# A change to a kernel

A Trainium2 kernel in raw Bass. Each change is traced through the code before it is run; then its result is given, and at the end why.

## The inputs

From the reference program:

~~~python
kernel_name = 'mk_flamingo_gated_d1_seqx_r4_fe80a8'
~~~

The reference program's inputs, by name, type and shape:

~~~text
x: float32 [32, 112, 256]
ctx_1024: float32 [32, 375, 256]
mask_BxS2_bk0: bool [32, 375]
g_xattn: float32 [1]
g_ffn: float32 [1]
L0_xattn_kv_gate: float32 []
L0_xattn_gamma_media: float32 [256]
L0_xattn_beta_media: float32 [256]
L0_xattn_gamma_lat: float32 [256]
L0_xattn_beta_lat: float32 [256]
L0_xattn_Wq: float32 [256, 512]
L0_xattn_Wk: float32 [256, 512]
L0_xattn_Wv: float32 [256, 512]
L0_xattn_Wout: float32 [512, 256]
L0_ffn_conf_w: float32 [8, 256]
L0_ffn_conf_b: float32 [8]
L0_ffn_gate_w: float32 [8, 1024, 256]
L0_ffn_up_w: float32 [8, 1024, 256]
L0_ffn_down_w: float32 [8, 256, 1024]
L0_ffn_wealth: float32 [8]
~~~

## The kernel

This version passes the check below. Parts that the changes do not touch are left out, as marked.

~~~python
from contextlib import ExitStack
import concourse.bass as bass
from concourse import mybir
F32 = mybir.dt.float32
F32R = mybir.dt.float32r
F16 = mybir.dt.float16
I32 = mybir.dt.int32
U8 = mybir.dt.uint8
ALU = mybir.AluOpType
ACT = mybir.ActivationFunctionType
AX = mybir.AxisListType
P = 128
B, S, D = 32, 112, 256
SC = 375
CJ, CP = 3, 125
KD = D // P
H, DH = 8, 64
INNER = H * DH
MB = INNER // P
NK = SC + S + 1
QC = NK
TC = NK + S
KC = 4
KR = NK // KC
E, I = 8, 1024
IB = I // P
SCALE = DH ** -0.5
EPS = 1e-5
NEG = -1e30
PQ, PZ, PK, PV_, NPIECE = 0, 2, 4, 4 + MB, 4 + MB + KC
PRO = 2 + NPIECE
QB = MB // 2
SLOT_PIECES = {0: [PQ, PQ + 1], 2: [PK, PK + 1], 3: [PK + 2], 4: [PK + 3, PV_], 5: [PV_ + 1], 6: [PV_ + 2], 7: [PV_ + 3]}
SLOTS = 3
LN_MAX = D ** 0.5
TOP = 2.0 ** 14
P_TOP = 2.0 ** 12
TOK = B * S
PAIRS = B // 2
PADT = -(-(2 * S + P - 1) // P)
CAP = TOK + PADT * P - 2 * S
NT = (2 * TOK + E * (P - 1)) // P
XROWS = E * CAP + P
XW = D + 2
WCOL = 3 * KD * I
WG, WU, WD = 0, KD * I, 2 * KD * I
WPB = B // E
WCH = WCOL // WPB
AHEAD = 4
assert AHEAD * P * E <= 2 * (TOK - 2 * S)
WLD, WAHEAD = 8, 2
ORDER = (0, 2, 3, 1, 4, 5, 6, 7)
RCHAIN = 26
CHOOSE_AT = {2: (2, 2, 1), 3: (2, 2, 1), 4: (2, 1, 1)}
def build(nc, x, ctxt, mask, scal, lnw, wqkv, wout, confw, confbw, wffn, out):
    xs = nc.dram_tensor("routed_rows", (XROWS, XW), F32).ap()
    wsp = nc.dram_tensor("split_experts", (E, P, 2, WCOL), F32).ap()
    ctx = ExitStack()
    with ctx:
        def sem(name):
            return ctx.enter_context(nc.semaphore(name))
        def sb(name, shape, dt, stack=ctx):
            return stack.enter_context(nc.sbuf_tensor(name, shape, dt))
        def psum(name, shape, stack):
            return stack.enter_context(nc.psum_tensor(name, shape, F32))
# ... lines 66 to 71 left out
        before = sb("before", [1, E, E], F32)
# ... lines 73 to 127 left out
        zT = sb("zT", [P, KD, TC], F32, pa)
        wr = sb("wr", [P, 4, KD * INNER], F32, pa)
        wparts = sb("wparts", [P, 2, WCH], F32R, pa)
        kT[1] = sb("kT1", [P, 2, MB, NK], F16, pa)
# ... lines 132 to 156 left out
        bn = sb("bn", [P, 4, 6], F32, pa)
# ... lines 158 to 161 left out
        z = sb("z", [P, 4, D], F32, pa)
        ms = [sb(f"ms{i}", [S, NK], F32, pa) for i in range(2)]
        nmax = [sb(f"nmax{i}", [S, H], F32, pa) for i in range(2)]
        pr = [sb(f"pr{i}", [S, NK], F32, pa) for i in range(2)]
        rsum = [sb(f"rsum{i}", [S, H], F32, pa) for i in range(2)]
        pT = [sb(f"pT{i}", [KR, 2, KC, P], F16, pa) for i in range(2)]
        rinv = sb("rinv", [S, H], F32, pa)
        ao = sb("ao", [S, INNER], F32, pa)
        aoT = sb("aoT", [P, 2, MB, S], F16, pa)
        bn1 = sb("bn1", [S, 6], F32, pa)
        mv1 = sb("mv1", [S, 2], F32, pa)
        rs1 = sb("rs1", [S, 2], F32, pa)
        z2 = [sb(f"z2_{i}", [S, D], F32, pa) for i in range(2)]
        z2T = sb("z2T", [P, KD, S], F32, pa)
        wstage = wr[:, :, :].rearrange("p a c -> p (a c)")[:, 0:WCH]
        wsq = ws[:, :, :, :].rearrange("p h i c -> p (h i c)").bitcast(F32).rearrange("p (i c) -> p i c", i=4)
        pp = ExitStack()
        simP = [psum(f"simP{i}", [P, 512], pp) for i in range(2)]
        ptP = [psum(f"ptP{i}", [P, KC, P], pp) for i in range(2)]
        oP = psum("oP", [P, INNER], pp)
        fP = [psum(f"fP{i}", [P, 512], pp) for i in range(2)]
        tP = psum("tP", [P, 512], pp)
        aoT_P = tP[:, 0:MB * S].rearrange("p (m s) -> p m s", m=MB)
        y_P = tP[0:S, 0:D]
        z2T_P = tP[:, D:D + KD * S].rearrange("p (k s) -> p k s", k=KD)
        lg_P = tP[0:S, 480:480 + E]
        rank_P = ptP[1][0:S, 0, S:P]
        tot_P = ptP[1][0:S, 1, S:S + E]
        pp.close()
        pa.close()
        pb = ExitStack()
        W2 = sb("W2", [P, SLOTS, 2, WCOL], F32R, pb)
        xT = [sb(f"xT{i}", [P, 2, KD, P], F32R, pb) for i in range(2)]
        sg = [sb(f"sg{i}", [P, 512], F32, pb) for i in range(2)]
        act_h = [sb(f"act_h{i}", [P, 512], F32, pb) for i in range(2)]
        aT = [[sb(f"aT{t}{i}", [P, 2, IB // 2, P], F32R, pb) for i in range(2)] for t in range(2)]
        ysb = [sb(f"ysb{i}", [P, D], F32, pb) for i in range(2)]
        ppb = ExitStack()
        gP = [psum(f"gP{i}", [P, 512], ppb) for i in range(2)]
        uP = [psum(f"uP{i}", [P, 512], ppb) for i in range(2)]
        aP = [psum(f"aP{i}", [P, IB // 2, P], ppb) for i in range(2)]
        xP = psum("xP", [P, KD, P], ppb)
        yP = psum("yP", [P, D], ppb)
        ppb.close()
        pb.close()
        s_carry = sem("s_carry")
        s_wld, s_cld, s_const, s_ident, s_pad0 = sem("s_wld"), sem("s_cld"), sem("s_const"), sem("s_ident"), sem("s_pad0")
        s_squares, s_lnkv, s_bound, s_small, s_sch, s_fit = sem("s_squares"), sem("s_lnkv"), sem("s_bound"), sem("s_small"), sem("s_sch"), sem("s_fit")
        s_wsplit, s_wready, s_gate, s_dconst = sem("s_wsplit"), sem("s_wready"), sem("s_gate"), sem("s_dconst")
        s_xc = [sem(f"s_xc{i}") for i in range(2)]
        s_mask = [sem(f"s_mask{i}") for i in range(2)]
        s_xres = [sem(f"s_xres{i}") for i in range(2)]
        s_x1st = [sem(f"s_x1st{i}") for i in range(2)]
        s_bn, s_mv, s_rch, s_rstd, s_z = sem("s_bn"), sem("s_mv"), sem("s_rch"), sem("s_rstd"), sem("s_z")
        s_piece, s_phi, s_plo = sem("s_piece"), sem("s_phi"), sem("s_plo")
        s_zhi, s_zsplit, s_madd = sem("s_zhi"), sem("s_zsplit"), sem("s_madd")
        s_sim, s_max, s_exp, s_pt = sem("s_sim"), sem("s_max"), sem("s_exp"), sem("s_pt")
        s_pthi, s_ptlo, s_pv = sem("s_pthi"), sem("s_ptlo"), sem("s_pv")
        s_rinv, s_ao, s_aot, s_aohi, s_aolo, s_y, s_x1 = [sem(n) for n in (
            "s_rinv", "s_ao", "s_aot", "s_aohi", "s_aolo", "s_y", "s_x1")]
        s_bn1, s_mv1, s_rch1, s_rs1, s_z2, s_z2t, s_z2c, s_logit, s_lg = [sem(n) for n in (
            "s_bn1", "s_mv1", "s_rch1", "s_rs1", "s_z2", "s_z2t", "s_z2c", "s_logit", "s_lg")]
        s_rexp, s_route, s_oh, s_gexp, s_rank, s_slots, s_zcopy, s_scat = [sem(n) for n in (
            "s_rexp", "s_route", "s_oh", "s_gexp", "s_rank", "s_slots", "s_zcopy", "s_scat")]
        s_wst, s_whi, s_wlo, s_wput = sem("s_wst"), sem("s_whi"), sem("s_wlo"), sem("s_wput")
        s_order, s_padr, s_tab, s_tabch, s_padw = [sem(n) for n in ("s_order", "s_padr", "s_tab", "s_tabch", "s_padw")]
        s_wld2 = [sem(f"s_wld2_{i}") for i in range(WAHEAD)]
        s_xt = [sem(f"s_xt{i}") for i in range(4)]
        s_xtp, s_xthi, s_xtlo, s_gu, s_silu, s_act = [sem(n) for n in (
            "s_xtp", "s_xthi", "s_xtlo", "s_gu", "s_silu", "s_act")]
        s_at, s_athi, s_atlo, s_down, s_yw, s_add = [sem(n) for n in (
            "s_at", "s_athi", "s_atlo", "s_down", "s_yw", "s_add")]
        def need(eng, semaphore, count):
            if not isinstance(count, int) or count > 0:
                eng.wait_ge(semaphore, count)
        def apart(eng):
            eng.sem_inc(s_carry, 1)
        def holds(b, lo, hi):
            return lo <= b <= hi if isinstance(b, int) else True
        def seq(b, n):
            if isinstance(b, int) and b > B - 3 and n >= PK:
                n -= KD
            return b * NPIECE + (PRO + n)
        def zseq(b, k):
            return k if isinstance(b, int) and b == 0 else seq(b - 2, PZ + k)
        block = ctx.enter_context(nc.Block())
        @block.sync
        def _(sp):
            def load_rows(b, p):
                need(sp, s_z, b - 1)
                apart(sp)
                bb = bass.ds(b, 1)
                sp.dma_start(xc[p][:, :, :], ctxt[bb, :, :].rearrange("a (p j) d -> (a p) j d", j=CJ)).then_inc(s_xc[p], 16)
                sp.dma_start(xl[p][:, :], x[bb, :, :].rearrange("a s d -> (a s) d")).then_inc(s_xc[p], 16)
            def load_mask(b, p):
                need(sp, s_madd, b - 1)
                apart(sp)
                sp.dma_start(mraw[p][:, :], mask[bass.ds(b, 1), :].to_broadcast([S, SC])).then_inc(s_mask[p], 16)
            def load_residual(b, p):
                need(sp, s_x1, b - 1)
                apart(sp)
                sp.dma_start(xres[p][:, :], x[bass.ds(b, 1), :, :].rearrange("a s d -> (a s) d")).then_inc(s_xres[p], 16)
            def store_x1(b, p):
                sp.wait_ge(s_x1, b + 1)
                apart(sp)
                sp.dma_start(out[bass.ds(b * S, S), :], x1[p][:, :]).then_inc(s_x1st[p], 16)
            def stage_weights(e, q):
                sp.wait_ge(s_wready, 2)
                need(sp, s_wlo, e * WPB + q)
                apart(sp)
                sp.dma_start(wstage, wffn[bass.ds(e, 1), :, q * WCH:(q + 1) * WCH].rearrange("a p c -> (a p) c")).then_inc(s_wst, 16)
            def put_weights(e, q):
                sp.wait_ge(s_wlo, e * WPB + q + 1)
                apart(sp)
                sp.dma_start(wsp[bass.ds(e, 1), :, :, q * WCH:(q + 1) * WCH].rearrange("a p h c -> (a p) h c"),
                             wparts[:, :, :].bitcast(F32)).then_inc(s_wput, 16)
# ... lines 278 to 334 left out
        def _(pool):
            nc.gpsimd.memset(ident[:, :], 0.0).then_inc(s_ident, 1)
            nc.gpsimd.memset(ones[:, :], 1.0).then_inc(s_ident, 1)
            nc.gpsimd.memset(minus_half[:, :], -0.5)
            for i in range(2):
# ... lines 340 to 346 left out
            nc.gpsimd.memset(counts[:, :], 0.0)
            nc.gpsimd.memset(padrows[:, :], 0.0).then_inc(s_ident, 1)
            nc.gpsimd.iota(iot[:, :], pattern=[[1, 64]], base=0, channel_multiplier=1)
            nc.gpsimd.iota(iot2[:, 0, :, :], pattern=[[1, E], [0, E]], base=0, channel_multiplier=0)
            nc.gpsimd.iota(iot2[:, 1, :, :], pattern=[[0, E], [1, E]], base=0, channel_multiplier=0).then_inc(s_ident, 1)
            pool.wait_ge(s_ident, 4)
            nc.gpsimd.affine_select(out=ident[:, :], in_=ident[:, :], compare_op=ALU.not_equal, fill=1.0,
                                    base=0, pattern=[[-1, P]], channel_multiplier=1)
            nc.gpsimd.affine_select(out=earlier[:, :], in_=ones[0:S, 0:S], compare_op=ALU.is_gt, fill=0.0,
                                    base=0, pattern=[[1, S]], channel_multiplier=-1).then_inc(s_const, 1)
            pool.wait_ge(s_dconst, 1)
            pool.dma_start(xs[E * CAP:E * CAP + P, :], padrows[:, :]).then_inc(s_pad0, 16)
            pool.dma_start(out[TOK:TOK + P, :], padrows[:, 0:D]).then_inc(s_pad0, 16)
            def rstd(b):
                chain = [0]
                def link(ins):
                    chain[0] += 1
                    ins.then_inc(s_rch, 1)
                    pool.wait_ge(s_rch, b * 7 + chain[0])
                    apart(pool)
                pool.wait_ge(s_mv, b + 1)
                need(pool, s_z, b)
                apart(pool)
                link(nc.gpsimd.tensor_scalar(rs_t[:, :], mv[:, :, 1], EPS, None, ALU.add))
                link(nc.gpsimd.tensor_tensor(rs[:, :], rs_t[:, :], minus_half[:, 0:4], ALU.pow))
                lat = rs[:, 3:4]
                link(nc.gpsimd.tensor_tensor(rs_t[:, 0:1], mv[:, 3, 1:2], lat, ALU.mult))
                link(nc.gpsimd.tensor_scalar(rs_t[:, 1:2], rs_t[:, 0:1], lat, EPS, ALU.mult, ALU.add))
                link(nc.gpsimd.tensor_tensor(rs_t[:, 2:3], rs_t[:, 1:2], minus_half[:, 0:1], ALU.pow))
                link(nc.gpsimd.tensor_tensor(lat, lat, rs_t[:, 2:3], ALU.mult))
                link(nc.gpsimd.tensor_tensor(shift[:, :], mv[:, :, 0], rs[:, :], ALU.mult))
                nc.gpsimd.tensor_scalar(shift[:, :], shift[:, :], -1.0, None, ALU.mult).then_inc(s_rstd, 1)
            def rows_lo(b, p):
                pool.wait_ge(s_zhi, b + 1)
                apart(pool)
                nc.gpsimd.tensor_tensor(zTs[p][:, 1, :, :], zT[:, :, :], zTs[p][:, 0, :, :], ALU.subtract).then_inc(s_zsplit, 1)
            def mask_bias(b, p):
                pool.wait_ge(s_mask[p], load_count(b, p, 16))
                need(pool, s_max, H * (b - 1))
                apart(pool)
                nc.gpsimd.tensor_scalar(madd[p][:, 0:SC].rearrange("q (j r) -> q j r", j=CJ),
                                        mraw[p][:, :].rearrange("q (r j) -> q j r", j=CJ),
                                        NEG, None, ALU.mult).then_inc(s_madd, 1)
# ... lines 390 to 402 left out
                apart(pool)
                nc.gpsimd.tensor_tensor(wparts[:, 1, :], wstage, wparts[:, 0, :].bitcast(F32), ALU.subtract).then_inc(s_wlo, 1)
            def scatter(pair):
                pool.wait_ge(s_slots, pair + 1)
                pool.wait_ge(s_zcopy, pair * 2 + 2)
                if isinstance(pair, int) and pair == PAIRS - 1:
                    pool.wait_ge(s_padw, 16 * E)
                    for t in range(AHEAD):
                        pool.wait_ge(s_xt[t], 16)
                apart(pool)
                for p in range(2):
                    for c in range(2):
                        pool.indirect_dma_start(xs[:, :], bass.IndirectOffsetOnAxis(ap=slot_i[:, c, p:p + 1], axis=0),
                                                zrow[:, p, c, :], None).then_inc(s_scat, 16)
            def load_count(b, p, step):
                return (b // 2 + 1) * step if isinstance(b, int) else (b - p) * (step // 2) + step
            def load_tile(t, k):
                early = isinstance(t, int) and t < AHEAD
                row = pool.value_load(first_i[0:1, t:t + 1] if early else t_row_i[0:1, t:t + 1] if isinstance(t, int) else t_row_i[0:1, bass.ds(t, 1)],
                                      min_val=0, max_val=E * CAP)
                pool.dma_start(xt[k][:, :], xs[bass.ds(row, P), :]).then_inc(s_xt[k], 16)
            def body(b, p, j=None):
                if isinstance(b, int) and B - 2 <= b < B:
                    split_weights(b)
                if holds(b, 0, B - 2):
                    mask_bias(b + 1, 1 - p)
                if holds(b, 0, B - 3):
                    rows_lo(b + 2, p)
                if holds(b, 0, B - 4):
                    rstd(b + 3)
                if holds(b, 1, B):
                    rstd1(b - 1)
                if isinstance(b, int) and b == B:
                    pool.wait_ge(s_order, 1)
                    pool.wait_ge(s_padw, 16 * E)
                    pool.wait_ge(s_scat, 64 * (PAIRS - 1))
                    for t in range(AHEAD):
                        load_tile(t, t)
                if p == 1 and holds(b, 3, B + 1):
                    scatter((b - 3) // 2 if isinstance(b, int) else j - 1)
                if holds(b, 0, B - 3):
                    need(pool, s_z2, b)
                    split_weights(b)
            rstd(0)
            pool.wait_ge(s_sch, 3)
            nc.gpsimd.tensor_tensor(small[:, :], bound[:, :], minus_half[:, 0:5], ALU.pow).then_inc(s_small, 1)
            mask_bias(0, 0)
            rows_lo(0, 0)
            rstd(1)
            rows_lo(1, 1)
            rstd(2)
            body(0, 0)
            body(1, 1)
            with pool.Fori(1, PAIRS - 2) as j:
                body(j * 2, 0, j)
                body(j * 2 + 1, 1, j)
            for b in range(B - 4, B + 2):
                body(b, b % 2)
            def add_tile(t, k):
                pool.wait_ge(s_yw, t + 1)
                apart(pool)
                pool.indirect_dma_start(out[:, :], bass.IndirectOffsetOnAxis(ap=xt[k][:, D:D + 1].bitcast(I32), axis=0),
                                        ysb[k % 2][:, :], None, compute_op=ALU.add).then_inc(s_add, 16)
            def step(t, k):
                if holds(t, 2, NT):
                    pool.wait_ge(s_add, t * 16 - 16)
                    apart(pool)
                if holds(t, AHEAD - 2, NT - 3):
                    load_tile(t + 2, (k + 2) % 4)
                if holds(t, 1, NT):
                    add_tile(t - 1, (k - 1) % 4)
            pool.wait_ge(s_tab, 1)
            pool.wait_ge(s_scat, 64 * PAIRS)
            pool.wait_ge(s_pad0, 32)
            pool.wait_ge(s_x1st[0], 16 * PAIRS)
            pool.wait_ge(s_x1st[1], 16 * PAIRS)
            for t in range(3):
                step(t, t % 4)
            with pool.Fori(0, 14) as j:
                for k in range(4):
                    step(j * 4 + (3 + k), (3 + k) % 4)
            for t in range(59, NT + 1):
                step(t, t % 4)
            pool.wait_ge(s_add, 16 * NT)
        @block.scalar
        def _(act):
            for i in range(3):
                act.dma_start(wr[:, i, :], wqkv[i, :, :]).then_inc(s_wld, 16)
            act.dma_start(wr[:, 3, :], wout[:, :]).then_inc(s_wld, 16)
            act.dma_start(scal_sb[:, :], scal[0:1, :].to_broadcast([P, 3])).then_inc(s_cld, 16)
            act.dma_start(lnv[:, :, :], lnw[:, :, :]).then_inc(s_cld, 16)
            act.dma_start(confT[:, :, :], confw[:, :, :]).then_inc(s_cld, 16)
            act.dma_start(confb[:, :, :].rearrange("p a e -> p (a e)"), confbw[0:1, :].to_broadcast([S, 2 * E])).then_inc(s_cld, 16)
            act.wait_ge(s_cld, 64)
            nc.scalar.activation(gates[:, :], scal_sb[:, 0:2], ACT.Tanh).then_inc(s_gate, 1)
            act.wait_ge(s_lnkv, 1)
            nc.scalar.activation(lnsq[:, 0:2, :], lnv[:, 0:4:2, :], ACT.Square, scale=LN_MAX, accum_out=sq[:, 4:5])
            nc.scalar.activation(lnsq[:, 2:4, :], lnv[:, 1:4:2, :], ACT.Square, accum_out=sq[:, 5:6])
            nc.scalar.activation(lnsq[:, 4, :], lnkv[:, 0, :], ACT.Square, scale=LN_MAX, accum_out=sq[:, 6:7])
            nc.scalar.activation(lnsq[:, 5, :], lnkv[:, 1, :], ACT.Square, accum_out=sq[:, 7:8])
            act.wait_ge(s_wld, 64)
            for i in range(4):
                last = nc.scalar.activation(wsq[:, i, :], wr[:, i, :], ACT.Square, accum_out=sq[:, i:i + 1])
            last.then_inc(s_squares, 1)
            def weights_hi(i):
                act.wait_ge(s_fit, 1)
                nc.scalar.activation(ws[:, 0, i, :], wr[:, i, :], ACT.Copy, scale=fit[:, i:i + 1]).then_inc(s_wsplit, 1)
            def norm_rows(b, p, part):
                if part == 0:
                    act.wait_ge(s_rstd, b + 1)
                    need(act, s_piece, 0 if isinstance(b, int) and b == 0 else zseq(b - 1, KD - 1) + 1)
                    for i in range(2):
                        nc.scalar.activation(z[0:CP, i, :], xc[p][:, i, :], ACT.Identity, bias=shift[0:CP, i:i + 1], scale=rs[0:CP, i:i + 1])
                else:
                    nc.scalar.activation(z[0:CP, 2, :], xc[p][:, 2, :], ACT.Identity, bias=shift[0:CP, 2:3], scale=rs[0:CP, 2:3])
                    nc.scalar.activation(z[0:S, 3, :], xl[p][:, :], ACT.Identity, bias=shift[0:S, 3:4], scale=rs[0:S, 3:4]).then_inc(s_z, 1)
            def rows_out(b):
                need(act, s_zsplit, b)
                if isinstance(b, int) and b == 0:
                    act.wait_ge(s_fit, 2)
                for k in range(KD):
                    act.wait_ge(s_piece, zseq(b, k) + 1)
                    nc.scalar.activation(zT[:, k, 0:SC], fP[k][:, 0:SC], ACT.Identity,
                                         bias=lnv[:, 1, k:k + 1], scale=lnv[:, 0, k:k + 1]).then_inc(s_phi, 1)
            def rows_hi(b, p):
                act.wait_ge(s_plo, zseq(b, KD - 1) + 1)
                nc.scalar.activation(zTs[p][:, 0, :, :], zT[:, :, :], ACT.Copy).then_inc(s_zhi, 1)
            def piece_hi(b, p, n):
                act.wait_ge(s_piece, seq(b - 1, n) + 1)
                src = fP[n % 2]
                if n < PZ:
                    o, i = qT[p][:, 0, n * QB:(n + 1) * QB, 0:S], src[:, 0:QB * S].rearrange("p (m s) -> p m s", m=QB)
                elif n < PV_:
                    o, i = kT[p][:, 0, n - PK, :], src[:, 0:NK]
                else:
                    o, i = v[p][:, 0, n - PV_, :], src[0:KR, 0:INNER]
                nc.scalar.activation(o, i, ACT.Copy, scale=1.0 / TOP).then_inc(s_phi, 1)
            def exps(b, p, h):
                n = b * H + h
                act.wait_ge(s_max, n + 1)
                need(act, s_pt, n - 1)
                nc.scalar.activation(pr[h % 2][:, :], ms[h % 2][:, :], ACT.Exp, bias=nmax[p][:, h:h + 1], scale=-1.0,
                                     accum_out=rsum[p][:, h:h + 1]).then_inc(s_exp, 1)
            def probs_hi(b, h):
                n = b * H + h
                act.wait_ge(s_pt, n + 1)
                need(act, s_pv, n - 1)
                nc.scalar.activation(pT[h % 2][:, 0, :, 0:S], ptP[h % 2][0:KR, :, 0:S], ACT.Copy, scale=P_TOP).then_inc(s_pthi, 1)
            def heads_out_hi(b):
                act.wait_ge(s_aot, b + 1)
                nc.scalar.activation(aoT[:, 0, :, :], aoT_P, ACT.Copy, scale=1.0 / P_TOP).then_inc(s_aohi, 1)
            def norm2_out(b):
                act.wait_ge(s_z2t, b + 1)
                nc.scalar.activation(z2T[:, :, :], z2T_P, ACT.Copy).then_inc(s_z2c, 1)
            def copy_rows(b, p, pair):
                act.wait_ge(s_z2, b + 1)
                need(act, s_scat, pair * 64)
                nc.scalar.activation(zrow[:, p, 0, 0:D], z2[p][:, :], ACT.Copy)
                nc.scalar.activation(zrow[:, p, 1, 0:D], z2[p][:, :], ACT.Copy).then_inc(s_zcopy, 1)
            def route_exps(pair):
                act.wait_ge(s_lg, pair * 2 + 2)
                nc.scalar.activation(ex[:, :, :], lg[:, :, :], ACT.Exp, scale=-1.0).then_inc(s_rexp, 1)
            def route_gap(pair):
                act.wait_ge(s_oh, pair + 1)
                nc.scalar.activation(gexp[:, :], gap[:, :], ACT.Exp).then_inc(s_gexp, 1)
            def body(b, p, last_pair=None):
                for h in range(H):
                    if h == 4 and holds(b, 1, B):
                        heads_out_hi(b - 1)
                    if holds(b, 0, B - 3):
                        if h == 1:
                            rows_out(b + 2)
                        if h == 2:
                            rows_hi(b + 2, p)
                    if holds(b, 0, B - 2):
                        for n in SLOT_PIECES.get(h, []):
                            piece_hi(b + 1, 1 - p, n)
                    if h < 2 and holds(b, 1, B):
                        probs_hi(b - 1, H - 2 + h)
                    if h >= 2 and holds(b, 0, B - 1):
                        probs_hi(b, h - 2)
                    if holds(b, 0, B - 1):
                        exps(b, p, h)
                    if h == 7 and holds(b, 1, B):
                        norm2_out(b - 1)
                    if h in (5, 6) and holds(b, 0, B - 4):
                        norm_rows(b + 3, 1 - p, h - 5)
                    if h == 5 and holds(b, 2, B + 1):
                        copy_rows(b - 2, p, (b - 2) // 2 if isinstance(b, int) else last_pair)
                    if p == 1 and holds(b, 3, B + 1):
                        pair_ = (b - 3) // 2 if isinstance(b, int) else last_pair
                        if h == 1:
                            route_exps(pair_)
                        if h == 5:
                            route_gap(pair_)
            for part in range(2):
                norm_rows(0, 0, part)
            for i in range(2):
                weights_hi(i)
            rows_out(0)
            rows_hi(0, 0)
            for i in range(2, 4):
                weights_hi(i)
            for part in range(2):
                norm_rows(1, 1, part)
            for n in range(NPIECE):
                if n == PZ:
                    rows_out(1)
                    rows_hi(1, 1)
                elif n != PZ + 1:
                    piece_hi(0, 0, n)
            for part in range(2):
                norm_rows(2, 0, part)
            body(0, 0)
            body(1, 1)
            with act.Fori(1, PAIRS - 2) as j:
                body(j * 2, 0, j - 1)
                body(j * 2 + 1, 1, j - 1)
            for b in range(B - 4, B + 2):
                body(b, b % 2)
            def tile_hi(t, q):
                act.wait_ge(s_xtp, t + 1)
                nc.scalar.activation(xT[q][:, 0, :, :], xP[:, :, :], ACT.Copy).then_inc(s_xthi, 1)
            def silu(t, i):
                act.wait_ge(s_gu, t * 2 + (i + 1))
                need(act, s_act, (t - 1) * 2 + (i + 1))
                nc.scalar.activation(sg[i][:, :], gP[i][:, :], ACT.Silu).then_inc(s_silu, 1)
            def act_hi(t, q, i):
                act.wait_ge(s_at, t * 2 + (i + 1))
                need(act, s_down, t)
                nc.scalar.activation(aT[q][i][:, 0, :, :], aP[i][:, :, :], ACT.Copy).then_inc(s_athi, 1)
            def weigh(t, k):
                act.wait_ge(s_down, t + 2)
                need(act, s_add, (t - 1) * 16)
                nc.scalar.activation(ysb[k % 2][:, :], yP[:, :], ACT.Copy, scale=xt[k][:, D + 1:D + 2]).then_inc(s_yw, 1)
            def step(t, k):
                q = k % 2
                if holds(t, 0, NT - 1):
                    silu(t, 0)
                if holds(t, 1, NT):
                    act_hi(t - 1, 1 - q, 1)
                if holds(t, 0, NT - 2):
                    tile_hi(t + 1, 1 - q)
                if holds(t, 0, NT - 1):
                    silu(t, 1)
                if holds(t, 0, NT - 1):
                    act_hi(t, q, 0)
# ... lines 650 to 660 left out
        def _(dve):
            dve.wait_ge(s_ident, 4)
            nc.vector.tensor_copy(turn[:, :], iot[0:1, :])
            nc.vector.tensor_tensor(before[:, :, :], iot2[:, 1, :, :], iot2[:, 0, :, :], ALU.is_le)
# ... lines 665 to 673 left out
            def load_count(b, p, step):
                return (b // 2 + 1) * step if isinstance(b, int) else (b - p) * (step // 2) + step
            def norm_stats(b, p):
                dve.wait_ge(s_xc[p], load_count(b, p, 32))
                for i in range(CJ):
                    nc.vector.bn_stats(bn[0:CP, i, :], xc[p][:, i, :])
                nc.vector.bn_stats(bn[0:S, 3, :], xl[p][:, :]).then_inc(s_bn, 1)
                dve.wait_ge(s_bn, b + 1)
                need(dve, s_rstd, b)
                apart(dve)
                for i in range(CJ):
                    nc.vector.bn_aggr(mv[0:CP, i, :], bn[0:CP, i, :])
                nc.vector.bn_aggr(mv[0:S, 3, :], bn[0:S, 3, :]).then_inc(s_mv, 1)
            def latents_out(b):
                need(dve, s_zsplit, b)
                for k in range(KD):
                    dve.wait_ge(s_phi, zseq(b, k) + 1)
                    src = fP[k][:, SC:SC + S]
                    nc.vector.tensor_scalar(zT[:, k, SC:SC + S], src, lnkv[:, 0, k:k + 1], lnkv[:, 1, k:k + 1], ALU.mult, ALU.add)
                    nc.vector.tensor_scalar(zT[:, k, QC:QC + S], src, lnv[:, 2, k:k + 1], lnv[:, 3, k:k + 1], ALU.mult, ALU.add).then_inc(s_plo, 1)
            def piece_lo(b, p, n):
                dve.wait_ge(s_phi, seq(b - 1, n) + 1)
                src = fP[n % 2]
                if n < PZ:
                    half = slice(n * QB, (n + 1) * QB)
                    o, hi, i = qT[p][:, 1, half, 0:S], qT[p][:, 0, half, 0:S], src[:, 0:QB * S].rearrange("p (m s) -> p m s", m=QB)
                elif n < PV_:
                    o, hi, i = kT[p][:, 1, n - PK, :], kT[p][:, 0, n - PK, :], src[:, 0:NK]
                else:
                    o, hi, i = v[p][:, 1, n - PV_, :], v[p][:, 0, n - PV_, :], src[0:KR, 0:INNER]
                nc.vector.scalar_tensor_tensor(out=o, in0=i, scalar=1.0 / TOP, in1=hi, op0=ALU.mult, op1=ALU.subtract).then_inc(s_plo, 1)
# ... lines 705 to 713 left out
            def probs_lo(b, h):
                n = b * H + h
                dve.wait_ge(s_pthi, n + 1)
                nc.vector.scalar_tensor_tensor(out=pT[h % 2][:, 1, :, 0:S], in0=ptP[h % 2][0:KR, :, 0:S], scalar=P_TOP,
                                               in1=pT[h % 2][:, 0, :, 0:S], op0=ALU.mult, op1=ALU.subtract).then_inc(s_ptlo, 1)
            def sums_inverse(b, p):
                dve.wait_ge(s_exp, b * H + H)
                nc.vector.reciprocal(rinv[:, :], rsum[p][:, :]).then_inc(s_rinv, 1)
# ... lines 722 to 727 left out
            def heads_out_lo(b):
                dve.wait_ge(s_aohi, b + 1)
                nc.vector.scalar_tensor_tensor(out=aoT[:, 1, :, :], in0=aoT_P, scalar=1.0 / P_TOP, in1=aoT[:, 0, :, :],
                                               op0=ALU.mult, op1=ALU.subtract).then_inc(s_aolo, 1)
# ... lines 732 to 743 left out
            def norm2(b, p):
                dve.wait_ge(s_rs1, b + 1)
                need(dve, s_zcopy, b - 1)
                nc.vector.tensor_scalar(z2[p][:, :], x1[p][:, :], mv1[:, 0:1], rs1[:, 1:2], ALU.subtract, ALU.mult).then_inc(s_z2, 1)
            def per_expert(ap):
                return ap.unsqueeze(1).to_broadcast([S, 2, E])
            def per_batch(ap):
                return ap.unsqueeze(2).to_broadcast([S, 2, E])
            chain = [0]
            def after_last(pair):
                need(dve, s_route, pair * RCHAIN + chain[0])
            def link(ins):
                chain[0] += 1
                ins.then_inc(s_route, 1)
# ... lines 758 to 786 left out
            def route_rank(pair):
                dve.wait_ge(s_rank, pair + 1)
                link(nc.vector.tensor_tensor(tmp[:, :, :], rank_P.rearrange("p (a e) -> p a e", a=2), per_expert(counts[:, :]), ALU.add))
                after_last(pair)
                link(nc.vector.tensor_tensor(counts[:, :], counts[:, :], tot_P, ALU.add))
# ... lines 792 to 815 left out
            def over(ap):
                return ap.unsqueeze(1).to_broadcast([1, E, E])
# ... lines 818 to 831 left out
            def pad_rows():
                tlink(nc.vector.tensor_tensor(pad_row_f[:, :], counts[0:1, :], reg_off[:, :], ALU.add))
                nc.vector.tensor_copy(pad_row_i[:, :], pad_row_f[:, :]).then_inc(s_padr, 1)
            tchain = [0]
            def tlink(ins):
                tchain[0] += 1
                ins.then_inc(s_tabch, 1)
                dve.wait_ge(s_tabch, tchain[0])
            def body(b, p, j=None):
                for h in range(H):
                    routing = p == 1 and holds(b, 3, B + 1)
                    if routing:
                        pair_ = (b - 3) // 2 if isinstance(b, int) else j - 1
                    def choose_some(point):
                        if routing and h in CHOOSE_AT:
                            done = sum(sum(CHOOSE_AT[i]) for i in CHOOSE_AT if i < h) + sum(CHOOSE_AT[h][:point])
                            for n in range(done, done + CHOOSE_AT[h][point]):
                                choose(pair_, n)
                    if h == 3 and holds(b, 1, B):
                        heads_out(b - 1, 1 - p)
                    if holds(b, 0, B - 1):
                        masked_max(b, p, h)
                    if h == 2 and holds(b, 1, B):
                        sums_inverse(b - 1, 1 - p)
                    choose_some(0)
                    if h == 1 and holds(b, 2, B + 1):
                        logits(b - 2, p, (b - 2) // 2 if isinstance(b, int) else j - 1)
                    if h == 1 and holds(b, 0, B - 3):
                        latents_out(b + 2)
                    if holds(b, 0, B - 2):
                        for n in SLOT_PIECES.get(h, []):
                            piece_lo(b + 1, 1 - p, n)
                    if h == 4 and holds(b, 1, B):
                        heads_out_lo(b - 1)
                    if h == 6 and holds(b, 1, B):
                        norm2(b - 1, 1 - p)
                    choose_some(1)
                    if h == 5 and routing:
                        if holds(b, 0, B - 1):
                            dve.wait_ge(s_pthi, b * H + (h - 1))
                        route_rank(pair_)
                    if h < 2 and holds(b, 1, B):
                        probs_lo(b - 1, H - 2 + h)
                    if h >= 2 and holds(b, 0, B - 1):
                        probs_lo(b, h - 2)
                    choose_some(2)
                    if h == 5 and isinstance(b, int) and b == B - 1:
                        order_experts()
                        pad_rows()
                    if h == 5 and holds(b, 1, B):
                        residual(b - 1, 1 - p)
                    if holds(b, 0, B - 4):
                        if h == 3:
                            norm_stats(b + 3, 1 - p)
                    if routing:
                        if h == 6:
                            route_weights(pair_)
                        if h == 7:
                            route_place(pair_)
            def logits(b, p, pair):
                dve.wait_ge(s_logit, b + 1)
                need(dve, s_rexp, pair)
                nc.vector.tensor_tensor(lg[:, p, :], lg_P, confb[:, 0, :], ALU.add).then_inc(s_lg, 1)
            norm_stats(0, 0)
            dve.wait_ge(s_cld, 64)
            nc.vector.tensor_scalar(lnkv[:, :, :], lnv[:, 2:4, :], scal_sb[:, 2:3], None, ALU.mult).then_inc(s_lnkv, 1)
            def slink(n, ins):
                ins.then_inc(s_sch, 1)
                dve.wait_ge(s_sch, n)
            def weights_lo(i):
                dve.wait_ge(s_wsplit, i + 1)
                return nc.vector.scalar_tensor_tensor(out=ws[:, 1, i, :], in0=wr[:, i, :], scalar=fit[:, i:i + 1], in1=ws[:, 0, i, :],
                                                      op0=ALU.mult, op1=ALU.subtract)
            dve.wait_ge(s_bound, 1)
            slink(1, nc.vector.tensor_reduce(bound[:, 4:5], simP[0][:, 4:8], AX.X, ALU.add))
            slink(2, nc.vector.tensor_scalar(bound[:, 4:5], bound[:, 4:5], 2.0, 1e-30, ALU.mult, ALU.max))
            slink(3, nc.vector.tensor_scalar(bound[:, 0:4], simP[0][:, 0:4], 1e-30, None, ALU.max))
            dve.wait_ge(s_small, 1)
            slink(4, nc.vector.tensor_scalar(small[:, :].bitcast(I32), small[:, :].bitcast(I32), 0x7F800000, None, ALU.bitwise_and))
            nc.vector.tensor_scalar(fit[:, :], small[:, :], TOP, None, ALU.mult).then_inc(s_fit, 1)
            dve.wait_ge(s_fit, 1)
            nc.vector.tensor_scalar(lnkv[:, :, :], lnkv[:, :, :], fit[:, 4:5], None, ALU.mult)
            nc.vector.tensor_scalar(lnv[:, :, :], lnv[:, :, :], fit[:, 4:5], None, ALU.mult).then_inc(s_fit, 1)
            slink(5, nc.vector.tensor_scalar(held[:, :], fit[:, 0:3], small[:, 4:5], None, ALU.mult))
            nc.vector.tensor_tensor(twice[:, 0:1], held[:, 0:1], held[:, 1:2], ALU.mult)
            slink(6, nc.vector.tensor_tensor(twice[:, 1:2], held[:, 2:3], fit[:, 3:4], ALU.mult))
            slink(7, nc.vector.reciprocal(undo[:, :], twice[:, :]))
            nc.vector.tensor_scalar(sim_undo[:, :], undo[:, 0:1], -SCALE, None, ALU.mult)
            dve.wait_ge(s_gate, 1)
            nc.vector.tensor_scalar(gates[:, 0:1], gates[:, 0:1], undo[:, 1:2], None, ALU.mult).then_inc(s_fit, 1)
            weights_lo(0)
            weights_lo(1).then_inc(s_wready, 1)
            dve.wait_ge(s_fit, 3)
            latents_out(0)
            weights_lo(2)
            weights_lo(3).then_inc(s_wready, 1)
            norm_stats(1, 1)
            dve.wait_ge(s_const, 1)
            for n in range(NPIECE):
                if n == PZ:
                    latents_out(1)
                elif n != PZ + 1:
                    piece_lo(0, 0, n)
            norm_stats(2, 0)
            body(0, 0)
            body(1, 1)
            with dve.Fori(1, PAIRS - 2) as j:
                body(j * 2, 0, j)
                body(j * 2 + 1, 1, j)
            for b in range(B - 4, B + 2):
                body(b, b % 2)
            def tile_lo(t, q):
                dve.wait_ge(s_xthi, t + 1)
                nc.vector.tensor_tensor(xT[q][:, 1, :, :], xP[:, :, :], xT[q][:, 0, :, :].bitcast(F32), ALU.subtract).then_inc(s_xtlo, 1)
            def gated(t, i):
                dve.wait_ge(s_silu, t * 2 + (i + 1))
                need(dve, s_at, (t - 1) * 2 + (i + 1))
                nc.vector.tensor_tensor(act_h[i][:, :], uP[i][:, :], sg[i][:, :], ALU.mult).then_inc(s_act, 1)
            def act_lo(t, q, i):
                dve.wait_ge(s_athi, t * 2 + (i + 1))
                nc.vector.tensor_tensor(aT[q][i][:, 1, :, :], aP[i][:, :, :], aT[q][i][:, 0, :, :].bitcast(F32), ALU.subtract).then_inc(s_atlo, 1)
            def step(t, k):
                q = k % 2
                if holds(t, 0, NT - 1):
                    gated(t, 0)
                if holds(t, 1, NT):
                    act_lo(t - 1, 1 - q, 1)
                if holds(t, 0, NT - 2):
                    tile_lo(t + 1, 1 - q)
                if holds(t, 0, NT - 1):
                    gated(t, 1)
                if holds(t, 0, NT - 1):
                    act_lo(t, q, 0)
            def tile_table():
                tlink(nc.vector.tensor_tensor(placed[:, :, :], at_place[:, :, :], over(counts[0:1, :]), ALU.mult))
                tlink(nc.vector.tensor_reduce(cnt_p[:, :], placed[:, :, :], AX.X, ALU.add))
                tlink(nc.vector.tensor_scalar(nt_i[:, :], cnt_p[:, :], float(P - 1), None, ALU.add))
                tlink(nc.vector.tensor_scalar(nt_i[:, :], nt_i[:, :], P.bit_length() - 1, None, ALU.arith_shift_right))
                tlink(nc.vector.tensor_copy(nt_f[:, :], nt_i[:, :]))
                tlink(nc.vector.tensor_tensor(nt_cum[:, :, :], before[:, :, :], over(nt_f[:, :]), ALU.mult))
                tlink(nc.vector.tensor_reduce(tile_end[:, :], nt_cum[:, :, :], AX.X, ALU.add))
                tlink(nc.vector.tensor_copy(tile_end_i[:, :], tile_end[:, :]))
                tlink(nc.vector.tensor_tensor(past[:, :, :], turn[:, :].unsqueeze(2).to_broadcast([1, 64, E]),
                                              tile_end[:, :].unsqueeze(1).to_broadcast([1, 64, E]), ALU.is_ge))
                tlink(nc.vector.tensor_reduce(t_exp[:, :], past[:, :, :], AX.X, ALU.add))
                tlink(nc.vector.tensor_scalar(t_exp_i[:, :], t_exp[:, :], float(E - 1), None, ALU.min))
                tlink(nc.vector.tensor_tensor(jump[:, :], region[:, 1:E + 1], region[:, 0:E], ALU.subtract))
                tlink(nc.vector.scalar_tensor_tensor(out=jump[:, :], in0=nt_f[:, :], scalar=-float(P), in1=jump[:, :], op0=ALU.mult, op1=ALU.add))
                tlink(nc.vector.tensor_tensor(past_jump[:, :, :], past[:, :, :], jump[:, :].unsqueeze(1).to_broadcast([1, 64, E]), ALU.mult))
                tlink(nc.vector.tensor_reduce(t_row[:, :], past_jump[:, :, :], AX.X, ALU.add))
# ... lines 982 to 995 left out
        def _(pe):
            PARTS = [(0, 0), (0, 1), (1, 0)]
            def product(o, lhs, rhs, blocks):
                todo = [(k, a, c) for k in range(blocks) for a, c in PARTS]
                for n, (k, a, c) in enumerate(todo):
                    last = nc.tensor.matmul(o, lhs(k, a), rhs(k, c), start=n == 0, stop=n == len(todo) - 1)
                return last
            def weight(i):
                return ws[:, :, i, :].rearrange("p h (k c) -> p h k c", k=KD)
            def bank_free(number):
                need(pe, s_phi, number - 1)
                need(pe, s_plo, number - 1)
            def rows_T(b):
                pe.wait_ge(s_z, b + 1)
                for k in range(KD):
                    bank_free(zseq(b, k))
                    for i in range(CJ):
                        nc.tensor.transpose(fP[k][:, i * CP:(i + 1) * CP], z[0:CP, i, k * P:(k + 1) * P], ident[0:CP, 0:CP])
                    nc.tensor.transpose(fP[k][:, SC:SC + S], z[0:S, 3, k * P:(k + 1) * P], ident[0:S, 0:S]).then_inc(s_piece, 1)
# ... lines 1015 to 1065 left out
            def out_proj(b):
                pe.wait_ge(s_aolo, b + 1)
                wo = ws[:, :, 3, :].rearrange("p h (m d) -> p h m d", m=MB)
                product(y_P, lambda k, a: aoT[:, a, k, :], lambda k, a: wo[:, a, k, :], MB).then_inc(s_y, 1)
            def norm2_T(b, p):
                pe.wait_ge(s_z2, b + 1)
                for k in range(KD):
                    last = nc.tensor.transpose(z2T_P[:, k, :], z2[p][:, k * P:(k + 1) * P], ident[0:S, 0:S])
                last.then_inc(s_z2t, 1)
            def confidences(b):
                pe.wait_ge(s_z2c, b + 1)
                need(pe, s_lg, b)
                for k in range(KD):
                    last = nc.tensor.matmul(lg_P, z2T[:, k, :], confT[:, k, :], start=k == 0, stop=k == KD - 1)
                last.then_inc(s_logit, 1)
            def ranks(b, pair):
                pe.wait_ge(s_oh, pair + 1)
                pe.wait_ge(s_ptlo, b * H + 2 if holds(b, 0, B - 1) else B * H)
                nc.tensor.matmul(rank_P[:, 0:E], earlier[:, :], both[:, 0, :], start=True, stop=True)
                nc.tensor.matmul(rank_P[:, E:2 * E], earlier[:, :], both[:, 1, :], start=True, stop=False)
                nc.tensor.matmul(rank_P[:, E:2 * E], ones[0:S, 0:S], both[:, 0, :], start=False, stop=True)
                nc.tensor.matmul(tot_P, ones[0:S, 0:S], both[:, 0, :], start=True, stop=False)
                nc.tensor.matmul(tot_P, ones[0:S, 0:S], both[:, 1, :], start=False, stop=True).then_inc(s_rank, 1)
            def body(b, p, pair=None):
                for h in range(H):
                    if h % 2 == 0 and holds(b, 0, B - 1):
                        sims(b, p, h)
                    if h == 4 and holds(b, 1, B):
                        heads_T(b - 1)
                    if h == 1 and holds(b, 0, B - 3):
                        rows_T(b + 2)
                    if holds(b, 0, B - 2):
                        for n in SLOT_PIECES.get(h, []):
                            piece(b + 1, 1 - p, n)
                    if h == 5 and holds(b, 1, B):
                        out_proj(b - 1)
                    if h == 7 and holds(b, 1, B):
                        norm2_T(b - 1, 1 - p)
                    if h < 2 and holds(b, 1, B):
                        probs_T(b - 1, H - 2 + h)
                    if h == 5 and p == 1 and holds(b, 3, B + 1):
                        ranks(b, (b - 3) // 2 if isinstance(b, int) else pair)
                    if h >= 2 and holds(b, 0, B - 1):
                        probs_T(b, h - 2)
                    if h < 3 and holds(b, 1, B):
                        values(b - 1, 1 - p, H - 3 + h)
                    if h >= 3 and holds(b, 0, B - 1):
                        values(b, p, h - 3)
                    if h == 0 and holds(b, 2, B + 1):
                        confidences(b - 2)
            pe.wait_ge(s_const, 1)
            rows_T(0)
            pe.wait_ge(s_squares, 1)
            nc.tensor.matmul(simP[0][:, 0:8], ones[:, :], sq[:, :], start=True, stop=True).then_inc(s_bound, 1)
            pe.wait_ge(s_wready, 1)
            for n in range(NPIECE):
                if n == PZ:
                    rows_T(1)
                elif n != PZ + 1:
                    if n == PV_:
                        pe.wait_ge(s_wready, 2)
                    piece(0, 0, n)
            body(0, 0)
            body(1, 1)
            with pe.Fori(1, PAIRS - 2) as j:
                body(j * 2, 0)
                body(j * 2 + 1, 1, j - 1)
            for b in range(B - 4, B + 2):
                body(b, b % 2)
            def tile_T(t, k):
                pe.wait_ge(s_xt[k], t // 4 * 16 + 16 if isinstance(t, int) else (t - k) * 4 + 16)
                need(pe, s_xtlo, t)
                for i in range(KD):
                    last = nc.tensor.transpose(xP[:, i, :], xt[k][:, i * P:(i + 1) * P], ident[:, :])
                last.then_inc(s_xtp, 1)
            def weights_of(slot_, a, off, n):
                return W2[:, bass.ds(slot_, 1), a, off:off + n].rearrange("p s c -> p (s c)")
            def gate_up(t, q, i, slot_):
                if i == 0:
                    pe.wait_ge(s_xtlo, t + 1)
                need(pe, s_act, (t - 1) * 2 + (i + 1))
                for o, w in ((gP[i], WG), (uP[i], WU)):
                    last = product(o[:, :], lambda k, a: xT[q][:, a, k, :],
                                   lambda k, a: weights_of(slot_, a, w + k * I + i * 512, 512), KD)
                last.then_inc(s_gu, 1)
            def act_T(t, i):
                pe.wait_ge(s_act, t * 2 + (i + 1))
                need(pe, s_atlo, (t - 1) * 2 + (i + 1))
                for m in range(IB // 2):
                    last = nc.tensor.transpose(aP[i][:, m, :], act_h[i][:, m * P:(m + 1) * P], ident[:, :])
                last.then_inc(s_at, 1)
            def down(t, q, slot_):
                pe.wait_ge(s_atlo, t * 2 + 2)
                need(pe, s_yw, t)
                product(yP[:, :], lambda k, a: aT[q][k // 4][:, a, k % 4, :],
                        lambda k, a: weights_of(slot_, a, WD + k * D, D), IB).then_inc(s_down, 1)
            def expert_of(t):
                ap = t_exp_i[0:1, t:t + 1] if isinstance(t, int) else t_exp_i[0:1, bass.ds(t, 1)]
                return pe.value_load(ap, min_val=0, max_val=E - 1)
            def weights_there(e, parts):
                for c in range(WAHEAD):
                    pe.wait_ge(s_wld2[c], e * (16 * WLD // WAHEAD) + 16 * parts // WAHEAD)
# ... lines 1168 to 1200 left out
def kernel(**inputs):
# ... lines 1202 to 1206 left out
    def blocks(w):
        r, c = w.shape[-2:]
        w = w.reshape(w.shape[:-2] + (r // P, P, c))
        return np.moveaxis(w, -3, -2).reshape(w.shape[:-3] + (P, r // P * c))
    vec = lambda name: a[name].reshape(KD, P).T
    data = {
# ... lines 1213 to 1216 left out
        "lnw": np.stack([vec("L0_xattn_" + n) for n in ("gamma_media", "beta_media", "gamma_lat", "beta_lat")], axis=1),
        "wqkv": np.stack([blocks(a["L0_xattn_W" + n]) for n in "qkv"]),
        "wout": blocks(a["L0_xattn_Wout"]),
        "confw": blocks(a["L0_ffn_conf_w"].T).reshape(P, KD, E),
        "confbw": np.concatenate([a["L0_ffn_conf_b"], a["L0_ffn_wealth"]]).reshape(1, 2 * E),
# ... lines 1222 to 1224 left out
    aps = {k: nc.dram_tensor(k, w.shape, mybir.dt.from_np(w.dtype), kind="ExternalInput").ap() for k, w in data.items()}
    out = nc.dram_tensor("out", (TOK + P, D), F32, kind="ExternalOutput").ap()
# ... lines 1227 to 1230 left out
~~~

## The check

Each version is built for the chip and then run in the instruction-level simulator with its race detector on. The run must end, and the outputs must be finite and agree with the reference within bounds. A version can fail by a data race, a semaphore race, a deadlock, NaN or inf, wrong values, a read of memory that it has not written, or a refusal by the build. The simulator fills memory that was never written with NaN and refuses most reads of bytes that still belong to an earlier tile.

## Change 1, to the kernel above

~~~diff
--- before.py
+++ after.py
@@ -205,7 +205,8 @@
         ppb.close()
         pb.close()
         s_carry = sem("s_carry")
-        s_wld, s_cld, s_const, s_ident, s_pad0 = sem("s_wld"), sem("s_cld"), sem("s_const"), sem("s_ident"), sem("s_pad0")
+        s_wld = [sem(f"s_wld{i}") for i in range(4)]
+        s_cld, s_const, s_ident, s_pad0 = sem("s_cld"), sem("s_const"), sem("s_ident"), sem("s_pad0")
         s_squares, s_lnkv, s_bound, s_small, s_sch, s_fit = sem("s_squares"), sem("s_lnkv"), sem("s_bound"), sem("s_small"), sem("s_sch"), sem("s_fit")
         s_wsplit, s_wready, s_gate, s_dconst = sem("s_wsplit"), sem("s_wready"), sem("s_gate"), sem("s_dconst")
         s_xc = [sem(f"s_xc{i}") for i in range(2)]
@@ -446,11 +447,11 @@
             rstd(0)
             pool.wait_ge(s_sch, 3)
             nc.gpsimd.tensor_tensor(small[:, :], bound[:, :], minus_half[:, 0:5], ALU.pow).then_inc(s_small, 1)
+            rstd(1)
             mask_bias(0, 0)
             rows_lo(0, 0)
-            rstd(1)
+            rstd(2)
             rows_lo(1, 1)
-            rstd(2)
             body(0, 0)
             body(1, 1)
             with pool.Fori(1, PAIRS - 2) as j:
@@ -486,13 +487,13 @@
             pool.wait_ge(s_add, 16 * NT)
         @block.scalar
         def _(act):
-            for i in range(3):
-                act.dma_start(wr[:, i, :], wqkv[i, :, :]).then_inc(s_wld, 16)
-            act.dma_start(wr[:, 3, :], wout[:, :]).then_inc(s_wld, 16)
             act.dma_start(scal_sb[:, :], scal[0:1, :].to_broadcast([P, 3])).then_inc(s_cld, 16)
             act.dma_start(lnv[:, :, :], lnw[:, :, :]).then_inc(s_cld, 16)
             act.dma_start(confT[:, :, :], confw[:, :, :]).then_inc(s_cld, 16)
             act.dma_start(confb[:, :, :].rearrange("p a e -> p (a e)"), confbw[0:1, :].to_broadcast([S, 2 * E])).then_inc(s_cld, 16)
+            for i in range(3):
+                act.dma_start(wr[:, i, :], wqkv[i, :, :]).then_inc(s_wld[i], 16)
+            act.dma_start(wr[:, 3, :], wout[:, :]).then_inc(s_wld[3], 16)
             act.wait_ge(s_cld, 64)
             nc.scalar.activation(gates[:, :], scal_sb[:, 0:2], ACT.Tanh).then_inc(s_gate, 1)
             act.wait_ge(s_lnkv, 1)
@@ -500,8 +501,8 @@
             nc.scalar.activation(lnsq[:, 2:4, :], lnv[:, 1:4:2, :], ACT.Square, accum_out=sq[:, 5:6])
             nc.scalar.activation(lnsq[:, 4, :], lnkv[:, 0, :], ACT.Square, scale=LN_MAX, accum_out=sq[:, 6:7])
             nc.scalar.activation(lnsq[:, 5, :], lnkv[:, 1, :], ACT.Square, accum_out=sq[:, 7:8])
-            act.wait_ge(s_wld, 64)
             for i in range(4):
+                act.wait_ge(s_wld[i], 16)
                 last = nc.scalar.activation(wsq[:, i, :], wr[:, i, :], ACT.Square, accum_out=sq[:, i:i + 1])
             last.then_inc(s_squares, 1)
             def weights_hi(i):
@@ -597,9 +598,9 @@
                             route_gap(pair_)
             for part in range(2):
                 norm_rows(0, 0, part)
-            for i in range(2):
-                weights_hi(i)
+            weights_hi(0)
             rows_out(0)
+            weights_hi(1)
             rows_hi(0, 0)
             for i in range(2, 4):
                 weights_hi(i)
@@ -892,9 +893,11 @@
                 dve.wait_ge(s_logit, b + 1)
                 need(dve, s_rexp, pair)
                 nc.vector.tensor_tensor(lg[:, p, :], lg_P, confb[:, 0, :], ALU.add).then_inc(s_lg, 1)
-            norm_stats(0, 0)
             dve.wait_ge(s_cld, 64)
             nc.vector.tensor_scalar(lnkv[:, :, :], lnv[:, 2:4, :], scal_sb[:, 2:3], None, ALU.mult).then_inc(s_lnkv, 1)
+            norm_stats(0, 0)
+            dve.wait_ge(s_mv, 1)
+            norm_stats(1, 1)
             def slink(n, ins):
                 ins.then_inc(s_sch, 1)
                 dve.wait_ge(s_sch, n)
@@ -920,19 +923,18 @@
             dve.wait_ge(s_gate, 1)
             nc.vector.tensor_scalar(gates[:, 0:1], gates[:, 0:1], undo[:, 1:2], None, ALU.mult).then_inc(s_fit, 1)
             weights_lo(0)
-            weights_lo(1).then_inc(s_wready, 1)
             dve.wait_ge(s_fit, 3)
             latents_out(0)
+            weights_lo(1).then_inc(s_wready, 1)
             weights_lo(2)
             weights_lo(3).then_inc(s_wready, 1)
-            norm_stats(1, 1)
+            norm_stats(2, 0)
             dve.wait_ge(s_const, 1)
             for n in range(NPIECE):
                 if n == PZ:
                     latents_out(1)
                 elif n != PZ + 1:
                     piece_lo(0, 0, n)
-            norm_stats(2, 0)
             body(0, 0)
             body(1, 1)
             with dve.Fori(1, PAIRS - 2) as j:
@@ -1114,9 +1116,9 @@
                     if h == 0 and holds(b, 2, B + 1):
                         confidences(b - 2)
             pe.wait_ge(s_const, 1)
-            rows_T(0)
             pe.wait_ge(s_squares, 1)
             nc.tensor.matmul(simP[0][:, 0:8], ones[:, :], sq[:, :], start=True, stop=True).then_inc(s_bound, 1)
+            rows_T(0)
             pe.wait_ge(s_wready, 1)
             for n in range(NPIECE):
                 if n == PZ:
~~~

### Trace

**Step 1. The hunks, in order.**
- H1: `s_wld` becomes four semaphores, one per slot `wr[:, i, :]`.
- H2: Pool prologue becomes `rstd(0)`, `small`, `rstd(1)`, `mask_bias(0,0)`, `rows_lo(0,0)`, `rstd(2)`, `rows_lo(1,1)`. Touches `s_mv`, `s_z`, `s_zhi`, `s_zsplit`, `rs`, `shift`, `mv`.
- H3: ACT issues the four `s_cld` DMAs first, then the `wr` loads on `s_wld[i]`.
- H4: `act.wait_ge(s_wld[i], 16)` before each Square.
- H5: ACT order `weights_hi(0)`, `rows_out(0)`, `weights_hi(1)`, `rows_hi(0,0)`. Touches `ws`, `zT`, `s_wsplit`, `s_phi`.
- H6: DVE order `lnkv`, `norm_stats(0,0)`, `wait_ge(s_mv, 1)`, `norm_stats(1,1)`. Touches `bn`, `mv`, `s_xc`, `s_rstd`.
- H7: DVE `weights_lo(1)` moves after `latents_out(0)`, and `norm_stats(2,0)` moves before the piece loop.
- H8: PE bound matmul into `simP[0]` comes before `rows_T(0)`.

**Step 2. H1, H3, H4.** Does each Square read a landed slot? Each DMA has its own semaphore and the wait is for the full 16. The Trainium skill, "DMA: Bandwidth & Descriptors", states that the full 16 means all data landed and advises one semaphore per in-flight slot. `weights_hi` comes later on ACT, after all four waits. `weights_lo` is behind `s_wsplit`. `s_cld` is still waited at 64, the total of its four DMAs. Three more semaphores fit the 256 on the core, of which some are reserved. Other uses of `s_wld` in the omitted lines are not visible.

**Step 3. H6, `norm_stats(1,1)` early.** It waits `s_xc[1] >= load_count(1,1,32) = 32`. `load_rows(1,1)` has `need(sp, s_z, 0)`, which is no wait. The SP issue order lies in omitted lines 278–334.
- `bn` WAR against `bn_aggr` of batch 0: `dve.wait_ge(s_mv, 1)` closes it, the increment sitting on the last `bn_aggr` of the FIFO Vector queue.
- `mv` WAR against Pool: `need(dve, s_rstd, 1)`. `rstd(0)` is Pool's first step and needs only `s_mv >= 1`, so `s_rstd` reaches 1 and `s_mv` reaches 2.

**Step 4. H8 and the scale chain.** PE waits `s_squares >= 1`. ACT needs `s_cld`, `s_lnkv` (now DVE's first step after `s_cld`) and `s_wld[0..3]`. None depends on PE. The matmul raises `s_bound`, DVE runs `slink(1..3)`, Pool passes `s_sch >= 3` and raises `s_small`, and DVE raises `s_fit` to 1, 2, 3. `rows_T(0)` waits `s_z >= 1` from `norm_rows(0,0,1)`, which needs `s_rstd >= 1`, already met. `simP[0]` and `fP[k]` are different banks. The chain runs through.

**Step 5. H2, `rstd(1)` early.** It waits `s_mv >= 2` (step 3) and `need(pool, s_z, 1)`. The second wait orders the rewrite of `rs` and `shift` after ACT's reads for batch 0. ACT's `norm_rows(0,0,·)` comes before `weights_hi(0)` and does not depend on Pool beyond `rstd(0)`. `s_rstd` reaches 2. `minus_half` is only read by both `small` and `rstd`.

**Step 6. H5, H7, batch 0 rows.** `weights_hi(0)` waits `s_fit >= 1` and gives `s_wsplit = 1`, so `weights_lo(0)` runs. `rows_out(0)` waits `s_fit >= 2` and `s_piece >= 1, 2` (`zseq(0,k) = k`), giving `s_phi = 2`. In `rows_T(0)`, `bank_free(0)` and `bank_free(1)` need -1 and 0, so there is no wait. `latents_out(0)` waits `s_phi >= 1, 2` and gives `s_plo = 2`. `weights_hi(1)` gives `s_wsplit = 2`, and `weights_lo(1)` gives `s_wready = 1`. `rows_hi(0,0)` waits `s_plo >= 2` and gives `s_zhi = 1`. Pool's `rows_lo(0,0)` gives `s_zsplit = 1`. `weights_hi(2)` and `weights_hi(3)` release `weights_lo(2)` and `weights_lo(3)`, so `s_wready = 2`. No cycle arises here.

**Step 7. H7, `norm_stats(2,0)` early.** It waits `s_xc[0] >= load_count(2,0,32) = 64`. `load_rows(2,0)` needs `s_z >= 1`, which is met, and this also closes the WAR on `xc[0]`. Does DVE stall on a load that SP issues late? The SP order is not printed, so no claim is made. `need(dve, s_rstd, 2)` is met by step 5. The `bn` WAR against batch 1's `bn_aggr` is covered through `s_small`: DVE waited on its own later `s_sch` increments. `s_mv` reaches 3.

**Step 8. H2, `rstd(2)` before `rows_lo(1,1)`.** `rstd(2)` waits `s_mv >= 3` (step 7) and `need(pool, s_z, 2)`. `s_z = 2` comes from `norm_rows(1,1,1)`, which stands before ACT's piece loop. Its waits are `s_rstd >= 2` and `s_piece >= zseq(0,1)+1 = 2`, both met. So `rstd(2)` finishes without anything from the piece loop. Does it overwrite `rs` while ACT reads it for batch 1? `s_z >= 2` closes that. Does `norm_stats(2,0)` overwrite `mv` under `rstd(1)`? `s_rstd >= 2` closes that.

**Step 9. The piece loop, with numbers.** `NPIECE = 12`, `PRO = 14`.
- `seq(-1, n) = -12 + 14 + n = n + 2`, so n=0 is piece 2 and n=1 is piece 3.
- `zseq(1,k) = seq(-1, 2+k) = 4, 5`, and n=11 is piece 13.
- PE's `piece(0,0,0)` follows `s_wready >= 1`; its own waits are left out.
- `rows_T(1)` waits `s_z >= 2`, and `bank_free(4)` needs `s_phi, s_plo >= 3`, that is piece 2 evacuated. DVE reaches `piece_lo(0,0,0)` after step 7.
- `rows_out(1)` and `latents_out(1)` need `s_zsplit >= 1` (step 6). `rows_hi(1,1)` waits `s_plo >= 6` and gives `s_zhi = 2`.
- `rows_lo(1,1)` follows `rstd(2)`, which step 8 shows complete, so `s_zsplit = 2`.
- `norm_rows(2,0,0)` waits `s_rstd >= 3` and `s_piece >= zseq(1,1)+1 = 6`, both met.

No engine waits on a later step of its waiter.

**Step 10. Hand-over to the body.** The first `norm_stats(3,1)` in `body(0,0)` waits `s_bn >= 4` and `s_rstd >= 3`. The increments per semaphore keep their number and their per-engine order: `s_mv` 1,2,3, `s_wsplit` 1..4, `s_wready` 1,2, `s_phi`, `s_plo`. Every threshold is therefore met by the same increment as before. In `rstd`, `s_rch` counts `b*7+chain` still run in order 0,1,2.

**Step 11. Remaining neighbours.** `lnkv` is written at DVE's start and scaled after `s_fit >= 1`. ACT's Square reads of `lnkv` are ordered before that by `s_squares`, `s_bound`. `wsq` aliases `ws`, and `weights_hi(0)` follows the Squares through `s_squares`, `s_bound`, `s_fit`. `norm_stats(0,0)` now follows the `lnkv` write and shares no bytes with it. No instruction has a new operand or memory space. Left out and not judged: `piece`, the SP issue order, `split_weights`.

**Step 12. Weighing.** No fault was found in the printed lines. The riskiest new access is `bn_stats` of batch 1 writing `bn` straight after `bn_aggr` of batch 0, closed by `dve.wait_ge(s_mv, 1)`. Next is `bn_aggr` of batch 2 writing `mv`, closed by `need(dve, s_rstd, b)` with `rstd(1)` moved ahead. The remaining uncertainty is a deadlock through the unprinted SP order for `load_rows(1,1)` and `load_rows(2,0)`. The forecast is a pass.

Verdict before the run: it passes the check (chance of passing: 80 in 100).

### Result

The version passed the check. It also gave the right result on a Trainium2 chip.

## Why change 1 passed

A near version failed with a data race:

~~~text
RaceCondition: Single-core race (core 0)
WRITE(bn) without proper synchronization with prior op READ(bn) which is DVE instruction #37, but this WRITE is only synchronized with DVE instructions through #36.
Prior Instruction I-3075 : DVE BNStatsAggregate out=[dt.float32@mv_set:[[8, 125], [1, 2]]] in=[dt.float32@bn_set:[[24, 125], [1, 6]]] 
Current Instruction I-3080 : DVE BNStats wait:S[s_xc1]>=32 out=[dt.float32@bn_set:[[24, 125], [1, 6]]] in=[dt.float32@xc1_set:[[768, 125], [1, 256]]] 
~~~

From that version to this one:

~~~diff
--- before.py
+++ after.py
@@ -897,4 +897,5 @@
             nc.vector.tensor_scalar(lnkv[:, :, :], lnv[:, 2:4, :], scal_sb[:, 2:3], None, ALU.mult).then_inc(s_lnkv, 1)
             norm_stats(0, 0)
+            dve.wait_ge(s_mv, 1)
             norm_stats(1, 1)
             def slink(n, ins):
~~~

The weakest place is `bn`. The change puts `norm_stats(1, 1)` directly behind `norm_stats(0, 0)` on DVE, so batch 1's `bn_stats` overwrite the bytes that batch 0's `bn_aggr` read. Inside `norm_stats` the writes wait only on `s_xc[p]`; `need(dve, s_rstd, b)` stands after them and guards `mv`. The added `dve.wait_ge(s_mv, 1)` closes the gap, because the last `bn_aggr` of batch 0 carries `then_inc(s_mv, 1)`.

The near version lacks that line, and the message names this pair. I-3080, a `BNStats` waiting only `S[s_xc1]>=32` (`load_count(1, 1, 32)` = 32), writes `bn`, and I-3075, a `BNStatsAggregate`, reads it. The write is synchronized through #36, likely by `dve.wait_ge(s_bn, b + 1)`, while the read is #37.

The rule comes from the message: program order on DVE does not order a write behind an earlier read, and a wait on a completion increment does. The Trainium skill, "VectorE: DVE Perf Modes", reports stale data for a same-engine read after a write and gives no measurement of a write after a read. The near version on a chip: not run.

In the original kernel the `slink` waits on `s_sch` stood between these two calls. They now stand before `norm_stats(2, 0)` and protect it.

The trace in hindsight. Step 3 decided it: it found the overwrite of `bn` after batch 0's `bn_aggr` and closed it with `dve.wait_ge(s_mv, 1)`. Step 12 ranked this access as the riskiest, and the near version's message names the same pair. Step 3 is loose in calling `rstd(0)` Pool's first step: `pool.wait_ge(s_dconst, 1)` stands before it, and the finished run shows that wait is met.

Steps 3 and 7 left the SP issue order of `load_rows(1, 1)` and `load_rows(2, 0)` open, and the finished run settles that doubt against a deadlock. It also settles step 2's doubt about uses of `s_wld` in left-out lines. Step 9 rested on the unprinted waits of `piece`.

To carry over. When a reordering brings two calls that share a scratch buffer next to each other on DVE, list the waits that used to stand between them. Then check that the second call's first write waits, directly or through another engine that waited, on an increment carried by the first call's last read or, as with `slink`, by a later compute instruction on DVE, or that an explicit drain stands between.
